# A change to a kernel

A Trainium2 kernel in raw Bass. Each change is traced through the code before it is run; then its result is given, and at the end why.

## The inputs

From the reference program:

~~~python
kernel_name = 'mk_metaformer_d1_conv_nchw256_r4_d8863b'
~~~

The reference program's inputs, by name, type and shape:

~~~text
x: float32 [16, 64, 56, 56]
L0_conv_weight: float32 [64, 64, 3, 3]
L0_conv_bias: float32 [64]
L0_ffn_W_gat: float32 [64, 16]
L0_ffn_att_src: float32 [4, 4]
L0_ffn_att_dst: float32 [4, 4]
L0_ffn_b_gat: float32 [16]
L0_ffn_ln_gamma: float32 [16]
L0_ffn_ln_beta: float32 [16]
L0_ffn_W1: float32 [4, 64, 128]
L0_ffn_b1: float32 [4, 128]
L0_ffn_W2: float32 [4, 128, 64]
L0_ffn_b2: float32 [4, 64]
L0_ffn_edge_index: int32 [2, 262144]
~~~

## The kernel

This version passes the check below. Parts that the changes do not touch are left out, as marked.

~~~python
from contextlib import ExitStack, contextmanager
import concourse.bass as bass
from concourse import mybir
F32 = mybir.dt.float32
BF16 = mybir.dt.bfloat16
F16 = mybir.dt.float16
I32 = mybir.dt.int32
U32 = mybir.dt.uint32
U16 = mybir.dt.uint16
ALU = mybir.AluOpType
ACT = mybir.ActivationFunctionType
AX = mybir.AxisListType
P = 128
B, CH, HGT, WID = 16, 64, 56, 56
# ... lines 15 to 23 left out
PARTS = 2
# ... lines 25 to 36 left out
QUAD = P // CHUNKS
# ... lines 38 to 43 left out
HEADS, DIM = 4, 4
# ... lines 45 to 47 left out
BLK = 1024
BLK_BITS, LO_BITS = 10, 7
HI = BLK // P
NB = M // BLK
# ... lines 52 to 57 stand in the diff
RUN = 4
RUN_BITS = 2
FIELDS = 2
CODE_LOW, CODE_SIGN = 1 << 10, 15
CODE_HALF = M // 2
# ... lines 63 to 68 stand in the diff
PARTS_U = P // RUN_ROWS
UG = 8
# ... lines 71 to 75 left out
NG = -(-MAX_UNITS // UG)
# ... lines 77 to 79 left out
ID_W = -(-NG * UG // P)
PLACES = NG * UG
ALL_PLACES = PLACES + SG * RUN_COLS * P // RUN_ROWS
assert 1 << RUN_BITS == RUN and 1 << UNIT_RUN_BITS == RUN_ROWS and PARTS_U * U == RUN
BLKS = NB + 1
TWIN = 64
RANK_STEPS = 2 * NB
# ... lines 87 to 89 left out
EXPERTS, HID = 4, 128
HALF_BLK = BLK // 2
PIECE = 64
ROOT_BITS = 0x5F3759DF
PIECES = BLK // PIECE
IMAGE_PIECES = HGT * WID // PIECE
IMAGE_MUL, IMAGE_SHIFT = 1338, 16
# ... lines 97 to 113 left out
        self.sem, self.base, self.k = sem, 0, 0
# ... lines 115 to 117 left out
def link(eng, instr, sig):
    instr.then_inc(sig.sem, 1)
    sig.k += 1
    eng.wait_ge(sig.sem, sig.value)
# ... lines 122 to 128 left out
        sig.base, sig.k = (i - start) * per_trip + first, 0
        yield i
        assert sig.k == per_trip, sig.k
    sig.base, sig.k = first + (stop - start) * per_trip, 0
def build(nc, x, conv_w, conv_b, w_gat, att_src, att_dst, b_gat, ln_g, ln_b, w1, b1, w2, b2, edges, out):
    ctx = ExitStack()
    with ctx:
        def sb(name, shape, dt=F32):
            return ctx.enter_context(nc.sbuf_tensor(name, shape, dt))
        def sems(names):
            return {n: ctx.enter_context(nc.semaphore(n)) for n in names.split()}
# ... lines 140 to 152 left out
        ones = sb("ones", [P, P])
# ... lines 154 to 157 left out
        lane = sb("lane", [P, P])
        unit_no = sb("unit_no", [P, ID_W])
# ... lines 160 to 162 left out
        scratch_i = sb("scratch_i", [P, P], I32)
# ... lines 164 to 172 left out
        earlier = sb("earlier", [P, EXPERTS, EXPERTS])
        lane_no = sb("lane_no", [P, 1])
        order_i = sb("order_i", [P, NB], I32)
        piece_i = sb("piece_i", [P, NB * 2 * PIECES], I32)
        fold = sb("fold", [P, CH])
        thin = sb("thin", [P, QUAD])
        fan = sb("fan", [P, P])
        A = ctx.enter_context(nc.psum_tensor("A", [P, 4, 512], F32))
        C = ctx.enter_context(nc.psum_tensor("C", [P, 4, 512], F32))
        with ExitStack() as ph:
            def tb(name, shape, dt=F32):
                return ph.enter_context(nc.sbuf_tensor(name, shape, dt))
# ... lines 185 to 190 left out
            X, D = [], []
# ... lines 192 to 206 left out
            rec = tb("rec", [P, ECOLS // STEP, FIELDS, STEP], F16)
            blk_h = tb("blk_h", [P, ECOLS], BF16)
# ... lines 209 to 256 stand in the diff
                "conv_done summed mean2_ready centred2 squared2 var2_ready deviated2 rstd2_ready rstd2_spread tokens_ready "
                "projected rows_ready rows_stored sp_turns pool_turns "
# ... lines 259 to 365 left out
            def _(pool):
# ... lines 367 to 371 left out
                link(pool, pool.affine_select(out=ident[:], in_=ident[:], compare_op=ALU.not_equal, fill=1.0, base=0,
                                              pattern=[[-1, P]], channel_multiplier=1), step)
# ... lines 374 to 376 left out
                for r in range(2):
                    link(pool, pool.affine_select(out=fold[:], in_=fold[:], compare_op=ALU.not_equal, fill=1.0, base=-r * CH,
                                                  pattern=[[-1, CH]], channel_multiplier=1), step)
                link(pool, pool.tensor_copy(twin_h[:], fold[:]), step)
                link(pool, pool.memset(upto[:], -1.0), step)
                link(pool, pool.affine_select(out=upto[:], in_=upto[:], compare_op=ALU.is_gt, fill=0.0, base=1,
                                              pattern=[[-1, P]], channel_multiplier=1), step)
# ... lines 384 to 395 left out
                for c in range(CHUNKS):
                    for h in range(2):
                        link(pool, pool.affine_select(out=fan[:, h * CH:(h + 1) * CH], in_=fan[:, h * CH:(h + 1) * CH], compare_op=ALU.not_equal, fill=1.0,
                                                      base=-(c * QUAD + h), pattern=[[0, CH]], channel_multiplier=1), step)
                link(pool, pool.memset(eps_c[:], 1e-6), step)
                link(pool, pool.memset(eps_t[:], 1e-5), step)
                for k in range(2):
# ... lines 403 to 410 stand in the diff
                link(pool, pool.memset(earlier[:], 0.0), step)
                link(pool, pool.affine_select(out=earlier[:], in_=earlier[:], compare_op=ALU.is_ge, fill=1.0, base=0,
                                              pattern=[[-1, EXPERTS], [1, EXPERTS]], channel_multiplier=0), step)
                link(pool, pool.iota(scratch_i[:, 0:1], pattern=[[0, 1]], base=0, channel_multiplier=1), step)
                link(pool, pool.tensor_copy(lane_no[:], scratch_i[:, 0:1]), step)
                pool.memset(scratch_i[:], 0).then_inc(s["const_ready"], 1)
                n = PLACES * RUN * FIELDS // 8
                for k in range(8):
                    pool.dma_start(edge_d.rearrange("(p n) e -> p (n e)", p=RUN_ROWS)[:, k * n:(k + 1) * n], zeros_h[0:RUN_ROWS, 0:n].bitcast(F16)).then_inc(s["pads_written"], 16)
# ... lines 420 to 429 left out
            def part_of(u):
                b, part = u // PARTS, u % PARTS
                return b, b % 2, slice(part * PART_CHUNKS, (part + 1) * PART_CHUNKS), part
            def part_mean(pe, u):
                b, k, cs, part = part_of(u)
# ... lines 435 to 487 left out
            def _(pe):
                pe.wait_ge(s["rank_const"], 2)
                for b in range(NB):
                    pe.wait_ge(s["masks_ready"], b + 1)
                    for c in range(4):
                        mm = pe.matmul(C[:, c, :], tally[:, TWIN - 1 - b:TWIN - 1 - b + P], mask_h[:, b % 2, c * PSUM_COLS:(c + 1) * PSUM_COLS],
                                       start=(b == 0), stop=(b == NB - 1))
# ... lines 495 to 513 stand in the diff
                        mm = pe.matmul(C[:, k, 0:FIELDS * SLOT_COLS], hot_lo[:, j, t // LINE, :, t % LINE], fields[:, t // LINE, :, t % LINE],
                                       start=(j == 0 and t == 0), stop=(j == 1 and t == STEP - 1))
                    if part != 0:
                        mm.then_inc(s["step_sums"], 1)
                pe.wait_ge(s["base_ready"], 1)
                part_mean(pe, 0)
                for u in range(UNITS):
# ... lines 521 to 525 left out
                    part_spread(pe, u)
# ... lines 527 to 532 stand in the diff
                with pe.Fori(1, SG // 4) as i:
# ... lines 534 to 554 left out
                def image_pair(i, last=False):
                    for k in range(2):
                        b, g = i * 2 + k, i * 2 + k + SG // 2 + 1
                        sorts = not (last and k == 1)
# ... lines 559 to 565 stand in the diff
                        mm.then_inc(s["var2_ready"], 1)
                        if sorts:
                            sort_step(g, 1 - k, 0, 1)
# ... lines 569 to 585 left out
            def _(act):
# ... lines 587 to 589 left out
                def group_out(i, k):
# ... lines 591 to 593 left out
                    act.copy(run_slots[:, k].rearrange("p c v -> p v c"),
                             C[:, k, 0:FIELDS * SLOT_COLS].rearrange("p (v c) -> p v c", v=FIELDS)).then_inc(s["group_out"], 1)
                def deviations(eps, k, ready):
                    act.activation(dev[:].rearrange("p j h -> p (j h)"), C[0:TOK, k, VAR_AT:VAR_AT + 2 * TOK_TILES], ACT.Sqrt, bias=eps[0:TOK]).then_inc(ready, 1)
                def part_squares(u):
                    b, k, cs, part = part_of(u)
                    act.wait_ge(s["centred"], u + 1)
                    act.activation(S[:, cs], D[k][:, cs], ACT.Square).then_inc(s["squared"], 1)
                def part_deviations(u):
                    b, k, cs, part = part_of(u)
# ... lines 604 to 619 stand in the diff
                    if not (isinstance(b, int) and b == 0):
                        act.wait_ge(s["rows_stored"], b * 32)
                    act.copy(rows[:].rearrange("p (k j) f -> p k (j f)", k=2), C[0:TOK, 2:4, 0:14 * ROW]).then_inc(s["rows_ready"], 1)
                def image_pair(i, last=False):
                    for k in range(2):
                        b = i * 2 + k
                        act.wait_ge(s["centred2"], b + 1)
# ... lines 627 to 632 stand in the diff
                image_pair(0)
# ... lines 634 to 637 left out
            def _(dve):
                step = Signal(s["vstep"])
                def L(instr):
                    link(dve, instr, step)
                dve.wait_ge(s["edges_loaded"], 32)
                field_i = run[:].bitcast(I32)
# ... lines 644 to 651 left out
                L(dve.tensor_scalar(rec[:, :, 1, :], by_step, float(P), None, ALU.add))
                dve.engine_nop().then_inc(s["fields_ready"], 1)
                for b in range(NB):
# ... lines 655 to 738 stand in the diff
                        dve.wait_ge(s["ranks_taken"], b * 2 - 2)
                    dve.tensor_scalar(mask_h[:, b % 2], blk_h[:], float(b), None, ALU.is_equal).then_inc(s["masks_ready"], 1)
                def take(q):
# ... lines 742 to 744 left out
                    dve.wait_ge(s["masks_ready"], NB + b + 1)
                    dve.wait_ge(s["rank_ready"], q + 1)
# ... lines 747 to 751 left out
                def one_hot_step(i, k, j, which=None):
# ... lines 753 to 762 left out
                    if which != 0:
                        L(dve.tensor_tensor(hot_col, lanes(SLOT_COLS), over(slot_col[:, cols], SLOT_COLS), ALU.is_equal))
                def spread_step(i, k, j):
                    for v in range(FIELDS):
# ... lines 767 to 786 stand in the diff
                    L(dve.tensor_reduce(gmax[:, 0:n], vals, AX.X, ALU.max, apply_absolute_value=True))
# ... lines 788 to 825 left out
                def part_scale(u):
                    b, k, cs, part = part_of(u)
# ... lines 828 to 854 left out
                def quantise_and_sort(i, k):
# ... lines 856 to 861 stand in the diff
                    quantise_and_sort(0, k)
                with rolled(dve, 1, QCHUNKS // 2, step, 2 * (9 + SORT_LINKS)) as i:
# ... lines 864 to 866 left out
                def image_pair(i, last=False):
                    for k in range(2):
                        b, at = i * 2 + k, (i + SG // 4 + k, 1 - k)
                        sorts = not (last and k == 1)
                        if sorts:
                            one_hot_step(*at, 0)
                        dve.wait_ge(s["conv_done"], b + 1)
# ... lines 874 to 879 stand in the diff
                        dve.wait_ge(s["mean2_ready"], b + 1)
                        if not (isinstance(i, int) and i == 0):
                            dve.wait_ge(s[f"t_stored{k}"], i * 32)
                        dve.tensor_tensor(D[k], X[k], A[:, :, 0:CHUNK], ALU.subtract).then_inc(s["centred2"], 1)
# ... lines 884 to 896 left out
        with ExitStack() as ph:
            def tb(name, shape, dt=F32):
                return ph.enter_context(nc.sbuf_tensor(name, shape, dt))
# ... lines 900 to 903 left out
            nb = tb("nb", [P, NQ, HEADS])
# ... lines 905 to 935 left out
            one_2 = tb("one", [P, 2 * HI, 2])
# ... lines 937 to 947 stand in the diff
            x_loaded = [ctx.enter_context(nc.semaphore(f"x1_loaded{k}")) for k in range(X_BUFS)]
# ... lines 949 to 975 left out
            def _(sp):
# ... lines 977 to 987 left out
                def load_block(j):
                    q = block_at(sp, j)
                    if j >= 2:
                        sp.wait_ge(s["hidden"], (j - 1) * EXPERTS)
                    for h in range(2):
                        sp.dma_start(T[h * CH:(h + 1) * CH, j % 2].rearrange("c (q l) -> c q l", l=P),
                                     t_d.rearrange("c (q l) -> c q l", l=P)[:, bass.ds(q + h * (HI // 2), HI // 2), :]).then_inc(t_loaded[j % 2], 16)
                    if j >= X_BUFS:
                        sp.wait_ge(x_out[j % X_BUFS], j // X_BUFS * PIECES * 16)
                    for h in range(2):
                        sp.dma_start(X1[h * CH:(h + 1) * CH, j % X_BUFS].rearrange("c (q l) -> c q l", l=P),
# ... lines 999 to 1004 stand in the diff
                    rows = nc.values_load_multi_w_load_instructions(
                        piece_i[0:1, j * 2 * PIECES + PIECES:(j + 1) * 2 * PIECES], engines=[sp.engine], min_val=0, max_val=HGT * WID // PIECE - 1,
                        skip_runtime_bounds_check_because="pieces of an image, a remainder")[1]
                    sp.wait_ge(s["weighted"], (j + 1) * EXPERTS)
                    for p in range(PIECES):
                        h, at = p // (PIECES // 2), p % (PIECES // 2) * PIECE
                        sp.dma_start(out_pieces[bass.ds(places[p], 1), bass.ds(rows[p], 1)].rearrange("b k c n -> (b k c) n"),
                                     X1[h * CH:(h + 1) * CH, j % X_BUFS, at:at + PIECE]).then_inc(x_out[j % X_BUFS], 16)
# ... lines 1013 to 1190 left out
                def down(j, e):
                    v = j * EXPERTS + e
                    pe.wait_ge(s["gelu_ready"], v + 1)
                    if v:
                        pe.wait_ge(s["expert_out"], v)
                    for h in range(2):
                        mm = pe.matmul(A[h * CH:(h + 1) * CH, 2, :], w2s[:, e, :], hid[:, h, :], start=True, stop=True)
                    mm.then_inc(s["expert_done"], 1)
                    if e == 0:
                        pe.wait_ge(s["gate_ready"], j + 1)
                    if v:
                        pe.wait_ge(s["weighted"], v)
                    for q in range(HI // 2):
                        for h in range(2):
                            mm = pe.matmul(A[h * CH:(h + 1) * CH, 3, q * P:(q + 1) * P], gate[:, j % 4, h * (HI // 2) + q, e:e + 1].broadcast_to([P, CH]),
                                           ident[:], start=True, stop=True)
                    mm.then_inc(s["gate_spread"], 1)
# ... lines 1208 to 1232 left out
            def _(dve):
                step = Signal(s["vstep2"])
                def L(instr):
                    link(dve, instr, step)
# ... lines 1237 to 1331 left out
                def choose(c):
# ... lines 1333 to 1368 left out
                    dve.tensor_tensor(logit, stat, wide(one[:, :, 0:1], EXPERTS), ALU.subtract).then_inc(s["exp_in"], 1)
# ... lines 1370 to 1382 left out
                    for k, j in enumerate(CHOICES[c]):
                        rows = slice(k * HI, (k + 1) * HI)
                        if j >= 4:
                            dve.wait_ge(s["gate_spread"], (j - 3) * EXPERTS)
                        dve.tensor_tensor(gate[:, j % 4], rank[:, rows], one[:, rows, 1:2].broadcast_to([P, HI, EXPERTS]), ALU.mult).then_inc(s["gate_ready"], 1)
                def weigh_expert(j, e):
# ... lines 1389 to 1392 left out
                    dve.wait_ge(s["gate_spread"], v + 1)
                    dve.wait_ge(s["expert_out"], v + 1)
# ... lines 1395 to 1400 stand in the diff
                for g in range(NG):
                    late_steps = steps_due(g - 1)[1:2] if g else []
# ... lines 1403 to 1414 left out
                    for j, e in steps_due(g)[0:1]:
# ... lines 1416 to 1421 stand in the diff
        'L0_ffn_ln_gamma', 'L0_ffn_ln_beta', 'L0_ffn_W1', 'L0_ffn_b1', 'L0_ffn_W2', 'L0_ffn_b2', 'L0_ffn_edge_index']
# ... lines 1423 to 1436 left out
~~~

## The check

Each version is built for the chip and then run in the instruction-level simulator with its race detector on. The run must end, and the outputs must be finite and agree with the reference within bounds. A version can fail by a data race, a semaphore race, a deadlock, NaN or inf, wrong values, a read of memory that it has not written, or a refusal by the build. The simulator fills memory that was never written with NaN and refuses most reads of bytes that still belong to an earlier tile. The race detector takes semaphore waits and drains, with what follows from them, as order. Queue order serves between TensorE's matmuls and transposes, except in the row-tile case below; on another engine it does not order a compute instruction's write after an earlier compute instruction's read, whatever the distance. It also counts as data races, when nothing orders them, two engines on one PSUM bank and 32-partition quadrant, reads included; two matmuls from different row tiles of one tiling mode into one bank and quadrant; and two Pool instructions in which different Q7 cores both read or both write the same 16 partitions, the cores being counted from each operand's start partition. A wait on an engine's compute instruction covers its earlier compute instructions. Most reads of SBUF or PSUM bytes last written under another tensor's name are refused, padding included.

## Change 1, to the kernel above

~~~diff
--- before.py
+++ after.py
@@ -52,6 +52,7 @@
 NQ = M // P
 SORT_TILES = 64
 SG = ECOLS // SORT_TILES
+PLACE_AT = 256
 STEP = 32
 LINE = 4
 LINES = STEP // LINE
@@ -63,6 +64,8 @@
 assert CODE_LOW + CODE_HALF < 0x7C00
 RUN_COLS = -(-((P * SORT_TILES + NB * (RUN - 1)) // RUN) // P)
 SLOT_COLS = RUN_COLS * RUN
+RUN_MID = RUN_COLS * P // 2
+assert RUN_MID <= 2048
 U = 2
 UNIT_RUN_BITS = 6
 RUN_ROWS = U * P // RUN
@@ -209,48 +212,50 @@
             mask_h = tb("mask_h", [P, 2, ECOLS], BF16)
             base_h = tb("base_h", [P, ECOLS], BF16)
             group_tot = tb("group_tot", [P, SG])
-            group_base = tb("group_base", [P, SG])
             dev1 = tb("dev1", [PTOK, PARTS, PTOK_TILES, 2])
             rstd1 = tb("rstd1", [PTOK, PARTS, PTOK_TILES, 2])
             zeros_h = tb("zeros_h", [P, SG * NB], BF16)
-            keep = tb("keep", [P, SG, BLKS], BF16)
+            tri = tb("tri", [TWIN, P])
+            dif = tb("dif", [TWIN, TWIN])
+            run_row = tb("run_row", [TWIN, RUN_COLS * P], F16)
+            stepped = tb("stepped", [TWIN, RUN_COLS * P], BF16)
+            delta_h = tb("delta_h", [TWIN, SG, 3], BF16)
+            delta_f = tb("delta_f", [TWIN, 2, SG])
+            blk_no = tb("blk_no", [P, 1])
+            junk_t = tb("junk_t", [P, SG])
+            off_t = tb("off_t", [P, 2])
+            runs_i = tb("runs_i", [P, SG], I32)
+            runs_t = tb("runs_t", [P, SG])
+            thru_t = tb("thru_t", [P, SG])
+            shift_t = tb("shift_t", [P, SG])
+            bias_t = tb("bias_t", [P, SG + 1])
+            units_t = tb("units_t", [P, 1], I32)
+            key_t = tb("key_t", [P, 5])
+            fewer = tb("fewer", [P, 2, NB])
+            diag = tb("diag", [NB, 3, NB])
+            rows_b = tb("rows_b", [P, 3, NB])
             inj = tb("inj", [P, ECOLS])
             run = tb("run", [P, ECOLS])
             pos = tb("pos", [P, ECOLS])
             slot_lo, slot_col = (inj[:].bitcast(F16)[:, k * ECOLS:(k + 1) * ECOLS] for k in range(2))
             lane_h = tb("lane_h", [P, P, LINE], F16)
-            local = tb("local", [P, SG, BLKS])
-            delta = tb("delta", [P, SG, BLKS])
             flat_count = tb("flat_count", [P, NB * SG])
             hot_lo = tb("hot_lo", [P, 2, LINES, P, LINE], F16)
             hot_col = flat_count[:].bitcast(F16)[:, 0:SLOT_COLS * STEP].rearrange("p (n c t) -> p n c t", n=LINES, t=LINE)
             wide_rec = tb("wide_rec", [P, 2, LINES, FIELDS, SLOT_COLS, LINE], F16)
-            table = wide_rec[:].rearrange("p b n v c t -> p (b n v c t)").bitcast(F32)
-            flat_runs, flat_before = (table[:, k * NB * SG:(k + 1) * NB * SG] for k in range(2))
-            count, runs, before = (t.rearrange("p (b g) -> p b g", b=NB) for t in (flat_count[:], flat_runs, flat_before))
             table_g = hot_lo[:].rearrange("p b n l t -> p (b n l t)").bitcast(F32)
-            runs_g, shift_g = (table_g[:, k * BLKS * SG:(k + 1) * BLKS * SG].rearrange("p (g b) -> p g b", g=SG) for k in range(2))
-            units_i = tb("units_i", [P, NB], I32)
-            units_b = tb("units_b", [P, NB])
-            end_b = tb("end_b", [P, NB])
-            start_b = tb("start_b", [P, NB])
             run_no = tb("run_no", [P, RUN_COLS])
-            reached = tb("reached", [P, RUN_COLS, BLKS])
             place = tb("place", [P, RUN_COLS])
             place_i = tb("place_i", [P, RUN_COLS], I32)
             place_p = tb("place_p", [P, RUN_COLS], I32)
             slots = tb("slots", [P, 2, RUN_COLS], U32)
             run_slots = tb("run_slots", [P, 2, SLOT_COLS, FIELDS], F16)
             passed = tb("passed", [P, ID_W, NB])
-            rank_b = tb("rank_b", [P, NB])
-            order_b = tb("order_b", [P, NB])
-            rank_n = tb("rank_n", [P, NB * PIECES])
-            smaller = table_g[:, 0:NB * NB].rearrange("p (a b) -> p a b", b=NB)
-            gone = table_g[:, NB * NB:NB * NB + ID_W * NB].rearrange("p (n b) -> p n b", b=NB)
+            gone = table_g[:, 0:ID_W * NB].rearrange("p (n b) -> p n b", b=NB)
             unit_blk = tb("unit_blk", [P, ID_W])
             unit_blk_i = tb("unit_blk_i", [P, ID_W], I32)
             s = sems(
-                "const_ready rank_const masks_ready masks_counted base_ready rank_ready ranks_taken weights_loaded edges_loaded vstep pstep counted prefix_ready blocks_ready blk_stored "
+                "const_ready rank_const masks_ready masks_counted base_ready rank_ready ranks_taken keys_ready rows_keyed starts_ready rows_placed shift_ready delta_made delta_ready steps_ready places_ready weights_loaded edges_loaded vstep pstep counted prefix_ready blocks_ready blk_stored "
                 "pads_written xn_pad spread_steps step_sums group_out group_slots "
                 "fields_ready mean_ready centred squared var_ready deviated rstd_ready rstd_spread normed "
                 "quantised w_blocks w_turned w_ready "
@@ -403,8 +408,19 @@
                     link(pool, pool.memset(Q[k][:], 0.0), step)
                 link(pool, pool.memset(cw_bd[:], 0.0), step)
                 link(pool, pool.memset(zeros_h[:], 0.0), step)
-                link(pool, pool.memset(keep[:], 1.0), step)
-                link(pool, pool.memset(keep[:, :, 0:1], 0.0), step)
+                link(pool, pool.memset(tri[:], 1.0), step)
+                for h in range(2):
+                    link(pool, pool.affine_select(out=tri[:, h * TWIN:(h + 1) * TWIN], in_=tri[:, h * TWIN:(h + 1) * TWIN], compare_op=ALU.is_gt, fill=0.0, base=0,
+                                                  pattern=[[1, TWIN]], channel_multiplier=-1), step)
+                link(pool, pool.memset(dif[:], 0.0), step)
+                for less, fill in ((0, 1.0), (1, -1.0)):
+                    link(pool, pool.affine_select(out=dif[:, 0:BLKS], in_=dif[:, 0:BLKS], compare_op=ALU.not_equal, fill=fill, base=less,
+                                                  pattern=[[-1, BLKS]], channel_multiplier=1), step)
+                link(pool, pool.affine_select(out=dif[:, BLKS:BLKS + 1], in_=dif[:, BLKS:BLKS + 1], compare_op=ALU.not_equal, fill=1.0, base=-NB,
+                                              pattern=[[0, 1]], channel_multiplier=1), step)
+                for c in range(RUN_COLS):
+                    link(pool, pool.iota(scratch_i[:], pattern=[[1, P]], base=c * P - RUN_MID, channel_multiplier=0), step)
+                    link(pool, pool.tensor_copy(run_row[:, c * P:(c + 1) * P], scratch_i[0:TWIN, :]), step)
                 link(pool, pool.iota(scratch_i[:, 0:RUN_COLS], pattern=[[P, RUN_COLS]], base=0, channel_multiplier=1), step)
                 link(pool, pool.tensor_copy(run_no[:], scratch_i[:, 0:RUN_COLS]), step)
                 link(pool, pool.tensor_copy(lane_h[:], lane[:].rearrange("p (l k) -> p l k", k=1).broadcast_to([P, P, LINE])), step)
@@ -495,19 +511,30 @@
                     mm.then_inc(s["masks_counted"], 1)
                 pe.wait_ge(s["const_ready"], 1)
                 pe.wait_ge(s["counted"], 1)
-                n = NB * SG // 4
-                for k in range(4):
-                    mm = pe.matmul(A[:, k, 0:n], ones[0:TWIN, :], flat_count[0:TWIN, k * n:(k + 1) * n], start=True, stop=True)
-                mm.then_inc(s["prefix_ready"], 1)
+                pe.matmul(A[:, 0, 0:SG], tri[:], runs_t[0:TWIN, :], start=True, stop=True).then_inc(s["prefix_ready"], 1)
+                pe.wait_ge(s["keys_ready"], 1)
+                pe.matmul(A[:, 1, 0:2 * NB], ones[0:NB, :], diag[:, 0:2, :].rearrange("p k b -> p (k b)"), start=True, stop=True).then_inc(s["rows_keyed"], 1)
+                pe.wait_ge(s["starts_ready"], 1)
+                pe.matmul(A[:, 2, 0:3 * NB], ones[0:NB, :], diag[:].rearrange("p k b -> p (k b)"), start=True, stop=True).then_inc(s["rows_placed"], 1)
+                pe.wait_ge(s["shift_ready"], 1)
+                pe.matmul(A[0:TWIN, 3, 0:SG], dif[:], shift_t[0:TWIN, :], start=True, stop=True).then_inc(s["delta_made"], 1)
                 pe.wait_ge(s["w_blocks"], 1)
                 for t in range(TAPS):
                     mm = pe.transpose(C[:].bitcast(BF16)[:, t // 4, (t % 4) * P:(t % 4 + 1) * P], cw_bd[:, t, :], ident_h[:])
                 mm.then_inc(s["w_turned"], 1)
                 pe.wait_ge(s["w_ready"], 1)
-                def sort_step(g, k, j, part=None):
+                def places(g, k):
+                    pe.wait_ge(s["steps_ready"], g + 1)
+                    for c in range(RUN_COLS):
+                        mm = pe.matmul(C[:, k, PLACE_AT + c * 3:PLACE_AT + (c + 1) * 3], stepped[0:BLKS + 1, c * P:(c + 1) * P],
+                                       delta_h[0:BLKS + 1, bass.ds(g, 1), :].rearrange("p k v -> p (k v)"), start=True, stop=True)
+                    mm.then_inc(s["places_ready"], 1)
+                def sort_step(g, k, j, part=None, ahead=True):
                     if part != 1:
-                        if j == 0 and not (isinstance(g, int) and g < 2):
-                            pe.wait_ge(s["group_out"], g - 1)
+                        if j == 0 and not (isinstance(g, int) and g < 1):
+                            pe.wait_ge(s["group_out"], g)
+                        if j == 0 and ahead:
+                            places(g + 1, 1 - k)
                         pe.wait_ge(s["spread_steps"], (g * 2 + j + 1) * FIELDS)
                     fields = wide_rec[:, j].rearrange("p n v c t -> p n (v c) t")
                     for t in range(STEP) if part is None else range(part * STEP // 2, (part + 1) * STEP // 2):
@@ -527,6 +554,9 @@
                     rank_step(pe, u * 3 + 2)
                 for q in range(UNITS * 3, RANK_STEPS):
                     rank_step(pe, q)
+                pe.wait_ge(s["ranks_taken"], RANK_STEPS)
+                pe.wait_ge(s["delta_ready"], 1)
+                places(0, 0)
                 for k in range(2):
                     for j in range(2):
                         sort_step(k, k, j)
@@ -559,7 +589,7 @@
                         pe.wait_ge(s["summed"], b + 1)
                         mean_of(pe, X[k], s["mean2_ready"])
                         if sorts:
-                            sort_step(g, 1 - k, 0, 0)
+                            sort_step(g, 1 - k, 0, 0, not last)
                         pe.wait_ge(s["squared2"], b + 1)
                         for c in range(CHUNKS):
                             mm = pe.matmul(A[c * QUAD:(c + 1) * QUAD, 0, 0:CHUNK], thin[:], S[:, c, :], start=True, stop=True)
@@ -604,16 +634,26 @@
                     act.wait_ge(s["var_ready"], u + 1)
                     act.activation(dev1[:, part].rearrange("p j h -> p (j h)"), A[0:PTOK, cs.start, CHUNK:CHUNK + 2 * PTOK_TILES], ACT.Sqrt,
                                    bias=eps_c[0:PTOK]).then_inc(s["deviated"], 1)
+                def steps_of(g):
+                    if not (isinstance(g, int) and g == 0):
+                        act.wait_ge(s["places_ready"], g)
+                    act.activation(stepped[0:BLKS + 1, :], run_row[0:BLKS + 1, :], ACT.Sign, bias=bias_t[0:BLKS + 1, bass.ds(g, 1)]).then_inc(s["steps_ready"], 1)
                 part_squares(0)
                 for u in range(UNITS):
                     part_deviations(u)
                     if u + 1 < UNITS:
                         part_squares(u + 1)
+                act.wait_ge(s["delta_ready"], 1)
                 for k in range(2):
+                    steps_of(k)
+                for k in range(2):
+                    steps_of(k + 2)
                     group_out(0, k)
                 with act.Fori(1, SG // 4) as i:
                     for k in range(2):
+                        steps_of(i * 2 + k + 2)
                         group_out(i, k)
+                steps_of(SG // 2 + 2)
                 group_out(SG // 4, 0)
                 def rows_out(b):
                     act.wait_ge(s["projected"], b + 1)
@@ -627,6 +667,8 @@
                         act.activation(S[:], D[k], ACT.Square).then_inc(s["squared2"], 1)
                         act.wait_ge(s["var2_ready"], b + 1)
                         act.activation(std2[:], A[:, 0, 0:CHUNK], ACT.Sqrt, bias=eps_t[:]).then_inc(s["deviated2"], 1)
+                        if not last:
+                            steps_of(b + SG // 2 + 3)
                         if not (last and k == 1):
                             group_out(i + SG // 4 + k, 1 - k)
                         rows_out(b)
@@ -655,84 +697,85 @@
                     if b >= 2:
                         dve.wait_ge(s["masks_counted"], b - 1)
                     dve.tensor_scalar(mask_h[:, b % 2], blk_h[:], float(b), None, ALU.is_equal).then_inc(s["masks_ready"], 1)
+                dve.wait_ge(s["const_ready"], 1)
+                follows = mask_h[:, 0]
+                L(dve.tensor_copy(blk_no[:], lane_no[:]))
+                L(dve.tensor_scalar(blk_no[TWIN:P], lane_no[TWIN:P], -float(TWIN), None, ALU.add))
+                L(dve.tensor_scalar(off_t[:], blk_no[:].broadcast_to([P, 2]), float(NB), None, ALU.subtract))
+                L(dve.tensor_scalar(off_t[:, 0:1], off_t[:, 0:1], 0.0, None, ALU.is_equal))
+                L(dve.tensor_scalar(off_t[:, 1:2], off_t[:, 1:2], 1.0, 8.0 * RUN_MID, ALU.is_equal, ALU.mult))
+                L(dve.tensor_scalar(off_t[:, 1:2], off_t[:, 1:2], RUN_MID + 0.5, None, ALU.add))
+                L(dve.tensor_scalar(junk_t[:], lane[:, 0:SG], float(P * RUN_COLS), float(RUN_ROWS * PLACES), ALU.mult, ALU.add))
+                L(dve.tensor_scalar(junk_t[:], junk_t[:], off_t[:, 0:1], None, ALU.mult))
                 dve.wait_ge(s["masks_counted"], NB)
-                dve.wait_ge(s["const_ready"], 1)
                 counts = C[:].rearrange("p k n -> p (k n)")
                 L(dve.tensor_reduce(group_tot[:], counts.rearrange("p (g t) -> p g t", g=SG), AX.X, ALU.add))
-                dve.tensor_tensor(count[0:TWIN], fold[0:TWIN, 0:NB].rearrange("p (b k) -> p b k", k=1).broadcast_to([TWIN, NB, SG]),
-                                  group_tot[0:TWIN].rearrange("p (k g) -> p k g", k=1).broadcast_to([TWIN, NB, SG]), ALU.mult).then_inc(s["counted"], 1)
-                follows = mask_h[:, 0]
+                L(dve.tensor_scalar(runs_i[:], group_tot[:], float(RUN - 1), None, ALU.add))
+                L(dve.tensor_scalar(runs_i[:], runs_i[:], RUN_BITS, None, ALU.arith_shift_right))
+                dve.tensor_copy(runs_t[:], runs_i[:]).then_inc(s["counted"], 1)
+                dve.wait_ge(s["counted"], 1)
+                L(dve.tensor_tensor_scan(thru_t[:], runs_t[:], zeros_h[:, 0:SG], 0.0, ALU.add, ALU.add))
+                units, key, start, end, rank = (key_t[:, k:k + 1] for k in range(5))
+                L(dve.tensor_scalar(units_t[:], thru_t[:, SG - 1:SG], float(RUN_ROWS - 1), None, ALU.add))
+                L(dve.tensor_scalar(units_t[:], units_t[:], UNIT_RUN_BITS, None, ALU.arith_shift_right))
+                L(dve.tensor_copy(units, units_t[:]))
+                L(dve.scalar_tensor_tensor(out=key, in0=units, scalar=float(TWIN), in1=blk_no[:], op0=ALU.mult, op1=ALU.add))
+                for n, v in enumerate((key, units)):
+                    L(dve.tensor_scalar(diag[:, n, :], fold[0:NB, 0:NB], v[0:NB], None, ALU.mult))
+                dve.engine_nop().then_inc(s["keys_ready"], 1)
                 L(dve.memset(follows, 1.0))
                 L(dve.memset(follows.rearrange("p (g t) -> p g t", g=SG)[:, :, 0:1], 0.0))
                 L(dve.tensor_tensor_scan(inj[:], follows, counts, 0.0, ALU.mult, ALU.add))
-                def banks(t):
-                    return t.rearrange("p (k n) -> p k n", k=4)
-                n = NB * SG // 4
-                runs_i = field_i[:, 0:NB * SG]
+                dve.wait_ge(s["rows_keyed"], 1)
+                L(dve.tensor_scalar(fewer[:, 0], A[:, 1, 0:NB], key, None, ALU.is_lt))
+                L(dve.tensor_tensor(fewer[:, 1], fewer[:, 0], A[:, 1, NB:2 * NB], ALU.mult))
+                L(dve.tensor_reduce(rank, fewer[:, 0], AX.X, ALU.add))
+                L(dve.tensor_reduce(start, fewer[:, 1], AX.X, ALU.add))
+                L(dve.tensor_tensor(end, start, units, ALU.add))
+                L(dve.tensor_scalar(diag[:, 0, :], lane[0:NB, 0:NB], rank[0:NB], None, ALU.is_equal))
+                L(dve.tensor_scalar(diag[:, 0, :], diag[:, 0, :], blk_no[0:NB], None, ALU.mult))
+                for n, v in ((1, start), (2, end)):
+                    L(dve.tensor_scalar(diag[:, n, :], fold[0:NB, 0:NB], v[0:NB], None, ALU.mult))
+                dve.engine_nop().then_inc(s["starts_ready"], 1)
                 dve.wait_ge(s["prefix_ready"], 1)
-                L(dve.tensor_scalar(banks(runs_i), A[:, :, 0:n], float(RUN - 1), None, ALU.add))
-                L(dve.tensor_scalar(runs_i, runs_i, RUN_BITS, None, ALU.arith_shift_right))
-                L(dve.tensor_copy(flat_runs, runs_i))
-                L(dve.tensor_tensor_scan(flat_before, flat_runs, zeros_h[:], 0.0, ALU.add, ALU.add))
-                L(dve.tensor_tensor(flat_before, flat_before, flat_runs, ALU.subtract))
-                L(dve.tensor_reduce(start_b[:], runs, AX.X, ALU.add))
-                L(dve.tensor_scalar(units_i[:], start_b[:], float(RUN_ROWS - 1), None, ALU.add))
-                L(dve.tensor_scalar(units_i[:], units_i[:], UNIT_RUN_BITS, None, ALU.arith_shift_right))
-                L(dve.tensor_copy(units_b[:], units_i[:]))
+                local = A[:, 0, 0:SG]
+                L(dve.tensor_scalar(start, start, float(RUN_ROWS), None, ALU.mult))
+                L(dve.tensor_tensor(shift_t[:], thru_t[:], runs_t[:], ALU.subtract))
+                L(dve.tensor_tensor(shift_t[:], shift_t[:], junk_t[:], ALU.add))
+                L(dve.tensor_scalar(shift_t[:], shift_t[:], start, None, ALU.add))
+                dve.tensor_tensor(shift_t[:], shift_t[:], local, ALU.subtract).then_inc(s["shift_ready"], 1)
+                L(dve.memset(bias_t[:, SG:SG + 1], 0.0))
+                L(dve.tensor_scalar(bias_t[:, 0:SG], local, -1.0, None, ALU.mult))
+                L(dve.tensor_scalar(bias_t[:, 0:SG], bias_t[:, 0:SG], off_t[:, 1:2], None, ALU.add))
+                base_i = inj[:].bitcast(I32)
+                by_tile = inj[:].rearrange("p (g t) -> p g t", g=SG)
+                L(dve.scalar_tensor_tensor(out=base_i.rearrange("p (g t) -> p g t", g=SG),
+                                           in0=local.rearrange("p (g k) -> p g k", k=1).broadcast_to([P, SG, SORT_TILES]),
+                                           scalar=float(RUN), in1=by_tile, op0=ALU.mult, op1=ALU.add))
+                L(dve.tensor_scalar(base_i[0:TWIN], base_i[0:TWIN], (1 << 14) - TWIN, None, ALU.bitwise_and))
+                L(dve.tensor_scalar(base_i[TWIN:P], base_i[TWIN:P], TWIN - 1, None, ALU.bitwise_and))
+                L(dve.tensor_copy(base_h[:], base_i))
+                dve.wait_ge(s["rows_placed"], 1)
+                L(dve.tensor_copy(rows_b[:].rearrange("p k b -> p (k b)"), A[:, 2, 0:3 * NB]))
+                dve.wait_ge(s["delta_made"], 1)
+                L(dve.tensor_copy(delta_h[:, :, 0], A[0:TWIN, 3, 0:SG]))
+                L(dve.tensor_tensor(delta_f[:, 0], A[0:TWIN, 3, 0:SG], delta_h[:, :, 0], ALU.subtract))
+                L(dve.tensor_copy(delta_h[:, :, 1], delta_f[:, 0]))
+                L(dve.tensor_tensor(delta_f[:, 1], delta_f[:, 0], delta_h[:, :, 1], ALU.subtract))
+                dve.tensor_copy(delta_h[:, :, 2], delta_f[:, 1]).then_inc(s["delta_ready"], 1)
+                dve.engine_nop().then_inc(s["base_ready"], 1)
                 def across(v, n):
                     return v.rearrange("p (k b) -> p k b", k=1).broadcast_to([P, n, NB])
                 def down(v, n):
                     return v.rearrange("p (b k) -> p b k", k=1).broadcast_to([P, n, NB])
-                L(dve.scalar_tensor_tensor(out=end_b[:], in0=units_b[:], scalar=float(TWIN), in1=lane[:, 0:NB], op0=ALU.mult, op1=ALU.add))
-                L(dve.tensor_tensor(smaller, across(end_b[:], NB), down(end_b[:], NB), ALU.is_lt))
-                L(dve.tensor_reduce(rank_b[:], smaller, AX.X, ALU.add))
-                L(dve.tensor_tensor(smaller, smaller, across(units_b[:], NB), ALU.mult))
-                L(dve.tensor_reduce(start_b[:], smaller, AX.X, ALU.add))
-                L(dve.tensor_tensor(end_b[:], start_b[:], units_b[:], ALU.add))
-                L(dve.tensor_tensor(smaller, across(rank_b[:], NB), down(lane[:, 0:NB], NB), ALU.is_equal))
-                L(dve.tensor_tensor(smaller, smaller, across(lane[:, 0:NB], NB), ALU.mult))
-                L(dve.tensor_reduce(order_b[:], smaller, AX.X, ALU.add))
-                L(dve.tensor_scalar(order_i[:], order_b[:], float(HI), None, ALU.mult))
-                pieces = piece_i[:].rearrange("p (b v n) -> p b v n", v=2, n=PIECES)
-                image, place_in = pieces[:, :, 0, :], pieces[:, :, 1, :]
-                number = rank_n[:].rearrange("p (b n) -> p b n", n=PIECES)
-                L(dve.tensor_scalar(rank_b[:], order_b[:], float(PIECES), None, ALU.mult))
-                L(dve.tensor_tensor(number, rank_b[:].rearrange("p (b k) -> p b k", k=1).broadcast_to([P, NB, PIECES]),
-                                    lane[:, 0:PIECES].rearrange("p (k n) -> p k n", k=1).broadcast_to([P, NB, PIECES]), ALU.add))
-                L(dve.tensor_scalar(image, number, float(IMAGE_MUL), None, ALU.mult))
-                L(dve.tensor_scalar(image, image, IMAGE_SHIFT, None, ALU.arith_shift_right))
-                L(dve.scalar_tensor_tensor(out=place_in, in0=image, scalar=float(-IMAGE_PIECES), in1=number, op0=ALU.mult, op1=ALU.add))
-                L(dve.tensor_tensor(passed[:], across(start_b[:], ID_W), down(unit_no[:], ID_W), ALU.is_le))
-                L(dve.tensor_tensor(gone, across(end_b[:], ID_W), down(unit_no[:], ID_W), ALU.is_le))
+                L(dve.tensor_scalar(order_i[:], rows_b[:, 0], float(HI), None, ALU.mult))
+                L(dve.tensor_tensor(passed[:], across(rows_b[:, 1], ID_W), down(unit_no[:], ID_W), ALU.is_le))
+                L(dve.tensor_tensor(gone, across(rows_b[:, 2], ID_W), down(unit_no[:], ID_W), ALU.is_le))
                 L(dve.tensor_tensor(passed[:], passed[:], gone, ALU.subtract))
                 L(dve.tensor_tensor(passed[:], passed[:], across(lane[:, 0:NB], ID_W), ALU.mult))
                 L(dve.tensor_reduce(unit_blk[:], passed[:], AX.X, ALU.add))
                 L(dve.tensor_scalar(unit_blk_i[:], unit_blk[:], float(HI), None, ALU.mult))
                 dve.engine_nop().then_inc(s["blocks_ready"], 1)
-                L(dve.tensor_scalar(start_b[:], start_b[:], float(RUN_ROWS), None, ALU.mult))
-                L(dve.tensor_tensor(start_b[:], start_b[:], before[:, :, 0], ALU.subtract))
-                L(dve.tensor_tensor(shift_g[:, :, 0:NB].rearrange("p g b -> p b g"), before,
-                                    start_b[:].rearrange("p (b k) -> p b k", k=1).broadcast_to([P, NB, SG]), ALU.add))
-                L(dve.tensor_scalar(shift_g[:, :, NB], lane[:, 0:SG], float(P * RUN_COLS), float(RUN_ROWS * PLACES), ALU.mult, ALU.add))
-                L(dve.tensor_copy(runs_g[:, :, 0:NB], runs.rearrange("p b g -> p g b")))
-                L(dve.memset(runs_g[:, :, NB:BLKS], 0.0))
-                L(dve.tensor_tensor_scan(local[:].rearrange("p g b -> p (g b)"), keep[:].rearrange("p g b -> p (g b)"),
-                                         runs_g.rearrange("p g b -> p (g b)"), 0.0, ALU.mult, ALU.add))
-                L(dve.tensor_tensor(local[:], local[:], runs_g, ALU.subtract))
-                L(dve.tensor_tensor(shift_g, shift_g, local[:], ALU.subtract))
-                L(dve.tensor_copy(delta[:, :, 0:1], shift_g[:, :, 0:1]))
-                L(dve.tensor_tensor(delta[:, :, 1:BLKS], shift_g[:, :, 1:BLKS], shift_g[:, :, 0:NB], ALU.subtract))
-                mine = runs_g[:, :, 0:NB]
-                L(dve.tensor_tensor(mine, local[:, :, 0:NB], fold[:, 0:NB].rearrange("p (k b) -> p k b", k=1).broadcast_to([P, SG, NB]), ALU.mult))
-                L(dve.tensor_reduce(group_base[:], mine, AX.X, ALU.add))
-                base_i = inj[:].bitcast(I32)
-                by_tile = inj[:].rearrange("p (g t) -> p g t", g=SG)
-                L(dve.scalar_tensor_tensor(out=base_i.rearrange("p (g t) -> p g t", g=SG),
-                                           in0=group_base[:].rearrange("p (g k) -> p g k", k=1).broadcast_to([P, SG, SORT_TILES]),
-                                           scalar=float(RUN), in1=by_tile, op0=ALU.mult, op1=ALU.add))
-                L(dve.tensor_scalar(base_i[0:TWIN], base_i[0:TWIN], (1 << 14) - TWIN, None, ALU.bitwise_and))
-                L(dve.tensor_scalar(base_i[TWIN:P], base_i[TWIN:P], TWIN - 1, None, ALU.bitwise_and))
-                dve.tensor_copy(base_h[:], base_i).then_inc(s["base_ready"], 1)
                 L(dve.memset(pos[:], 0.0))
                 def mark(b):
                     if b >= 2:
@@ -767,20 +810,18 @@
                         dve.tensor_tensor(wide_rec[:, j, :, v], hot_col,
                                           rec[:, bass.ds(i * 4 + k * 2 + j, 1), v, :].rearrange("p k (n c t) -> p (k n) c t", c=1, t=LINE).broadcast_to([P, LINES, SLOT_COLS, LINE]),
                                           ALU.mult).then_inc(s["spread_steps"], 1)
+                def take_places(i, k):
+                    dve.wait_ge(s["places_ready"], i * 2 + k + 1)
+                    L(dve.tensor_reduce(place[:], C[:, k, PLACE_AT:PLACE_AT + 3 * RUN_COLS].rearrange("p (c v) -> p c v", v=3), AX.X, ALU.add))
                 def group_places(i, k):
-                    here = bass.ds(i * 2 + k, 1)
-                    L(dve.tensor_tensor(reached[:], local[:, here, :].broadcast_to([P, RUN_COLS, BLKS]),
-                                        run_no[:].rearrange("p (c k) -> p c k", k=1).broadcast_to([P, RUN_COLS, BLKS]), ALU.is_le))
-                    L(dve.tensor_tensor(reached[:], reached[:], delta[:, here, :].broadcast_to([P, RUN_COLS, BLKS]), ALU.mult))
-                    L(dve.tensor_reduce(place[:], reached[:], AX.X, ALU.add))
-                    L(dve.tensor_tensor(place_i[:], place[:], run_no[:], ALU.add))
+                    L(dve.scalar_tensor_tensor(out=place_i[:], in0=place[:], scalar=0.5, in1=run_no[:], op0=ALU.mult, op1=ALU.add))
                     L(dve.tensor_scalar(place_p[:], place_i[:], RUN_ROWS - 1, None, ALU.bitwise_and))
                     L(dve.tensor_scalar(place_i[:], place_i[:], UNIT_RUN_BITS, None, ALU.arith_shift_right))
                     if not (isinstance(i, int) and i == 0):
                         dve.wait_ge(sent[k], i * (RUN_COLS * 16))
                     dve.scalar_tensor_tensor(out=slots[:, k, :].bitcast(I32), in0=place_p[:], scalar=float(ALL_PLACES), in1=place_i[:],
                                              op0=ALU.mult, op1=ALU.add).then_inc(s["group_slots"], 1)
-                SORT_LINKS = 2 * 2 + 6
+                SORT_LINKS = 2 * 2 + 4
                 def quantise(vals, whole, quant, n):
                     def wide(v):
                         return v.rearrange("p (n k) -> p n k", k=1).broadcast_to([P, n, GROUP])
@@ -856,6 +897,8 @@
                     quantise_chunk(i, k)
                     for j in range(2):
                         one_hot_step(i, k, j)
+                        if j == 0:
+                            take_places(i, k)
                         spread_step(i, k, j)
                     group_places(i, k)
                 for k in range(2):
@@ -874,6 +917,7 @@
                         dve.scalar_tensor_tensor(out=X[k], in0=A[:, :, 0:CHUNK], scalar=cbias[:], in1=X[k],
                                                  op0=ALU.add, op1=ALU.add).then_inc(s["summed"], 1)
                         if sorts:
+                            take_places(*at)
                             spread_step(*at, 0)
                             dve.wait_ge(s["spread_steps"], (at[0] * 2 + at[1]) * 2 * FIELDS + FIELDS)
                             one_hot_step(*at, 1, 0)
@@ -937,11 +981,13 @@
             root_2 = tb("root", [P, 2 * HI, 2])
             beats_2 = tb("beats", [P, 2, 2 * HI, EXPERTS, EXPERTS])
             rank_2 = tb("rank", [P, 2 * HI, EXPERTS])
+            numbers = nb[:].rearrange("p q f -> p (q f)")[:, 0:NB * PIECES]
+            numbers_b = nb[:].rearrange("p q f -> p (q f)")[:, NB * PIECES:NB * (PIECES + 1)]
             beta = tb("beta", [P, EXPERTS])
             s = sems(
                 "nodes_loaded sorted_loaded src_ready pair_added vstep2 gaps_ready raw_fast raw_ready amax_rows amax_turned amax_diag amax_spread src_gaps dst_gaps damp_ready factors_ready "
                 "table_stored nodes_read lo_ready lo_turns lo_copied lo_stored lo_hot_ready lane_gaps lo_less_ready lo_gap_ready lo_hot_t_ready picked_ready picked_read rows_used "
-                "spread_ready scattered exp_in exp_ready gate_ready gate_spread hidden gelu_ready expert_done expert_out weighted "
+                "spread_ready scattered pieces_ready exp_in exp_ready gate_ready gate_spread hidden gelu_ready expert_done expert_out weighted "
             )
             lo_loaded = [ctx.enter_context(nc.semaphore(f"lo_loaded{k}")) for k in range(LO_BUFS)]
             t_loaded = [ctx.enter_context(nc.semaphore(f"t_loaded{k}")) for k in range(2)]
@@ -999,6 +1045,8 @@
                                      x1_d.rearrange("c (q l) -> c q l", l=P)[:, bass.ds(q + h * (HI // 2), HI // 2), :]).then_inc(x_loaded[j % X_BUFS], 16)
                 out_pieces = out.rearrange("b c r w -> b c (r w)").rearrange("b c (k n) -> b k c n", n=PIECE)
                 def store_block(j):
+                    if j == 0:
+                        sp.wait_ge(s["pieces_ready"], 1)
                     places = nc.values_load_multi_w_load_instructions(
                         piece_i[0:1, j * 2 * PIECES:j * 2 * PIECES + PIECES], engines=[sp.engine], min_val=0, max_val=B - 1,
                         skip_runtime_bounds_check_because="images of the pieces of a block of the table")[1]
@@ -1395,6 +1443,18 @@
                     L(dve.tensor_tensor(A[:, 3, :], plain[:, v % 2], A[:, 3, :], ALU.mult))
                     dve.tensor_tensor(mixed, mixed, A[:, 3, :], ALU.add).then_inc(s["weighted"], 1)
                     dve.wait_ge(s["weighted"], v + 1)
+                def number_pieces():
+                    pieces = piece_i[:].rearrange("p (b v n) -> p b v n", v=2, n=PIECES)
+                    image, place_in = pieces[:, :, 0, :], pieces[:, :, 1, :]
+                    number = numbers.rearrange("p (b n) -> p b n", n=PIECES)
+                    firsts = numbers_b
+                    L(dve.tensor_scalar(firsts, order_i[:], float(PIECES // HI), None, ALU.mult))
+                    L(dve.tensor_tensor(number, firsts.rearrange("p (b k) -> p b k", k=1).broadcast_to([P, NB, PIECES]),
+                                        lane[:, 0:PIECES].rearrange("p (k n) -> p k n", k=1).broadcast_to([P, NB, PIECES]), ALU.add))
+                    L(dve.tensor_scalar(image, number, float(IMAGE_MUL), None, ALU.mult))
+                    L(dve.tensor_scalar(image, image, IMAGE_SHIFT, None, ALU.arith_shift_right))
+                    L(dve.scalar_tensor_tensor(out=place_in, in0=image, scalar=float(-IMAGE_PIECES), in1=number, op0=ALU.mult, op1=ALU.add))
+                    dve.engine_nop().then_inc(s["pieces_ready"], 1)
                 pick_damp(0)
                 weigh(0)
                 spread_out(0)
@@ -1416,6 +1476,8 @@
                         weigh_expert(j, e)
                     for c in gates_due(g):
                         choose(c)
+                    if g == 2:
+                        number_pieces()
                 for j, e in steps_due(NG - 1)[1:2] + steps_due(NG):
                     weigh_expert(j, e)
 _INS = ['x', 'L0_conv_weight', 'L0_conv_bias', 'L0_ffn_W_gat', 'L0_ffn_att_src', 'L0_ffn_att_dst', 'L0_ffn_b_gat',
~~~

### Trace

1. Hunks in order.
- Constants: `PLACE_AT = 256`, `RUN_MID`.
- Buffers: `keep`, `local`, `delta`, `reached`, `group_base`, `rank_n` and others go. `tri`, `dif`, `run_row`, `stepped`, `delta_h`, `bias_t`, `diag`, `rows_b` and others come, with nine semaphores.
- Pool: builds `tri`, `dif`, `run_row`.
- PE: four small matmuls into A banks 0 to 3, `places` into C bank k columns 256 up, a tighter `group_out` wait.
- ACT: `steps_of`.
- DVE: block bases and ranks with partition = block; `take_places`; shorter `group_places`; `SORT_LINKS` 10 to 8.
- Second phase: `number_pieces` on `nb`, and `pieces_ready` for SP.

2. Sizes. M = 16·56·56 = 50176, NB = 49, BLKS = 50. `RUN_COLS` = ceil(2084/128) = 17, so SLOT_COLS = 68 and RUN_MID = 1088. The four C banks are scanned into `inj [P, ECOLS]`, so ECOLS = 2048 and SG = 32. Group sums use C columns 0:136 and places use 256:307, so one 512-column bank holds both without overlap. `run_row` spans -1088 to 1087, exact in F16.
Space: `local` and `delta` free 6400 bytes each, besides `keep`, `reached` and `rank_n`. `run_row` and `stepped` add 4352 each, and the rest is small. The total shrinks.

3. Are the constants right? `tri` keeps 1 where j - k > 0 in each 64-column half, so A[m, 0, g] sums runs of the blocks below m mod 64, on both twins. Rows 49 to 63 have zero counts, and (0+3)>>2 = 0, so row 49 carries the group total. `dif` has 1 at m = k and -1 at m = k+1 for m below 50; column 50 takes row 49. The outputs are d_m = shift_m - shift_(m-1), and row 50 = shift_49.

4. Does the sign trick give the place? `bias_t` = -local + 1088.5, so Sign sees r - local + 0.5, which is never zero. Row 50 adds 8·1088, which exceeds any total of at most 2176, so its sign is +1. The sum is (2·shift_b - shift_49) + shift_49 = 2·shift_b. `scalar=0.5` and `run_no` = c·128 + p then give shift_b + run, as before. `delta_h` splits into three bf16 parts, 24 bits, enough for shifts of a few hundred thousand. The result is exact.

5. The rank side. `diag` rows 0:49 summed through `ones[0:NB, :]` spread keys and units onto all partitions. `fewer[:, 0]` is keys < own key, and its sums give rank and start. Row 49 has key 49; only blocks with zero units could be below it, so its start is 0 and its shift is junk - total, matching the removed `shift_g[:, :, NB]`. The second `diag` puts block k at column rank[k], so `rows_b[:, 0]` is the order. DVE rewrites `diag` only after `dve.wait_ge(s["rows_keyed"], 1)`, which closes the write against PE's read.

6. First reads and banks in the prologue. `lane_no`, `run_row`, `tri`, `dif` and `zeros_h` are Pool writes before the `const_ready` increment, which DVE and PE wait for. `group_tot` is read after `masks_counted` reaches NB. PE's chain is prefix, rows_keyed, rows_placed, delta_made into banks 0, 1, 2, 3; DVE reads each bank after its own semaphore, so no bank is shared in time. `w_turned` transposes overwrite C after `shift_ready`, which follows the `inj` scan of `counts`. The conv side touches A only after `base_ready`, now incremented after the last A read. Each wait's producer precedes it without a cycle.

7. `base_h` on rows 49 to 63 and 113 to 127 now holds a masked total instead of a pure scan value. Is that harmful? It is finite, at most about 8400, and masked to 8 significant bits or fewer. The lines of `rank_step` are left out; a one-hot selection of row b would multiply it by zero. Printed lines show no fault.

8. Does `places` race with group sums? At `sort_step(g, k, 0)` PE waits for `group_out` ≥ g, so ACT has read groups 0 to g-1, and group g-1 was in bank 1-k. `places(g + 1, 1 - k)` then writes that bank. DVE's earlier `take_places` for g-1 was linked before that group's `spread_steps`, on which PE already waited. The PSUM page of the Trainium skill says a first matmul clears bits across its whole bank; here bank 1-k has no open accumulation. Then group g in bank k starts only after `spread_steps`, which follows the linked `take_places(g)`. No same-bank overlap remains. Before `places(0, 0)`, `ranks_taken` at RANK_STEPS covers the rank readers.

9. Does the chain deadlock? Start: `steps_of(0)` has no wait; `steps_of(1)` needs places_ready 1, from `places(0, 0)`. `steps_of(2)` needs 2, from `places(1, 1)` inside sort 0, which needs steps_ready 2: present. `steps_of(3)` needs `places(2, 0)` in sort 1, which needs `group_out` 1, done just before. Middle, i = 7, k = 1: `steps_of(17)` needs places(16) in sort 15, which needs group_out 15: groups 0 to 14 are out. Then `steps_of(18)`, then group 16 out.
Image b = 0: sort 17 issues places(18), needing steps_ready 19 (step 18 done) and group_out 17 (done). ACT then `steps_of(19)`. Image b = 13: sort 30 issues places(31); `steps_of(32)` reads column SG, written by `L(dve.memset(bias_t[:, SG:SG + 1], 0.0))`. Last pair: sort 31 has ahead false, and no steps follow. The chain ends cleanly.

10. `stepped` is a single buffer. `act.wait_ge(s["places_ready"], g)` means the matmuls of g-1 have finished reading before Sign rewrites it, and PE waits for steps_ready g+1. ACT's inputs come after `delta_ready`, which orders `bias_t`, and `run_row` through DVE's wait on `const_ready`.

11. Link counts. Old `group_places` had six links. Now `take_places` has one and `group_places` three, which is 4, so `SORT_LINKS` = 8 agrees. The image loop's count stands in lines left out.

12. Operands. Narrow outputs of the new instructions go to SBUF only; PSUM gets fp32 matmuls from them. `fewer[:, 1]` takes one PSUM tensor, and `local` is one PSUM input beside SBUF `inj`. In the matmul of `stepped` and `delta_h` both are bf16. The pointer bias at `bass.ds(g, 1)` is fp32 [51, 1]; the Trainium skill allows a per-partition pointer bias and does not say anything against a register offset.

13. `number_pieces`: order_i·(16//8) gives order·16, as before. `nb` has 392·4 = 1568 columns, and 784 + 49 = 833 fit. `firsts` and `number` are written before being read. Is `nb` dead at g == 2, on every engine? Its users stand in lines left out, so this cannot be closed, only left as a risk. SP's `pieces_ready` wait precedes the first load of `piece_i`, and DVE reaches g == 2 without needing an output store, as far as printed lines show: at most two expert steps per g come earlier.

14. Weighing. No printed line yields a fault. The riskiest new access is `places` into a bank shared in turn with ACT and DVE, closed by `pe.wait_ge(s["group_out"], g)` and by the linked `take_places` before `spread_step`. The residual doubt is `nb` reuse and the register-offset bias. The forecast is that the version passes.

Verdict before the run: it passes the check (chance of passing: 77 in 100).

### Result

The version passed the check. It also gave the right result on a Trainium2 chip.

## Why change 1 passed

A near version failed with a data race:

~~~text
PsumBankConflict: PSUM bank conflict (core 0): PE WRITE(C) and the earlier DVE READ(C) both use PSUM bank 4, partitions 0-31, and nothing orders them: the earlier instruction is DVE instruction #383 and engine PE is only synchronized with DVE instructions through #382.
Prior Instruction I-5202 : DVE CopyPredicated wait:S[ranks_taken]>=95 out=[dt.float32@pos_set:[[2048, 128], [1, 1024]]] in=[dt.uint16@mask_h_set:[[4096, 128], [1, 1024]], dt.float32@C_set:[[2048, 128], [1, 1024]]]  update:S[ranks_taken]++1
[cut]
~~~

From that version to this one (the hunks that bear on the fault; 8 others are left out):

~~~diff
--- before.py
+++ after.py
@@ -524,15 +524,16 @@
                 mm.then_inc(s["w_turned"], 1)
                 pe.wait_ge(s["w_ready"], 1)
-                def sort_step(g, k, j, part=None):
+                def places(g, k):
+                    pe.wait_ge(s["steps_ready"], g + 1)
+                    for c in range(RUN_COLS):
+                        mm = pe.matmul(C[:, k, PLACE_AT + c * 3:PLACE_AT + (c + 1) * 3], stepped[0:BLKS + 1, c * P:(c + 1) * P],
+                                       delta_h[0:BLKS + 1, bass.ds(g, 1), :].rearrange("p k v -> p (k v)"), start=True, stop=True)
+                    mm.then_inc(s["places_ready"], 1)
+                def sort_step(g, k, j, part=None, ahead=True):
                     if part != 1:
-                        if j == 0:
-                            if not (isinstance(g, int) and g < 2):
-                                pe.wait_ge(s["group_out"], g - 1)
-                                pe.wait_ge(s["group_slots"], g - 1)
-                            pe.wait_ge(s["steps_ready"], g + 1)
-                            for c in range(RUN_COLS):
-                                mm = pe.matmul(C[:, k, PLACE_AT + c * 3:PLACE_AT + (c + 1) * 3], stepped[0:BLKS + 1, c * P:(c + 1) * P],
-                                               delta_h[0:BLKS + 1, bass.ds(g, 1), :].rearrange("p k v -> p (k v)"), start=True, stop=True)
-                            mm.then_inc(s["places_ready"], 1)
+                        if j == 0 and not (isinstance(g, int) and g < 1):
+                            pe.wait_ge(s["group_out"], g)
+                        if j == 0 and ahead:
+                            places(g + 1, 1 - k)
                         pe.wait_ge(s["spread_steps"], (g * 2 + j + 1) * FIELDS)
                     fields = wide_rec[:, j].rearrange("p n v c t -> p n (v c) t")
@@ -554,4 +555,7 @@
                 for q in range(UNITS * 3, RANK_STEPS):
                     rank_step(pe, q)
+                pe.wait_ge(s["ranks_taken"], RANK_STEPS)
+                pe.wait_ge(s["delta_ready"], 1)
+                places(0, 0)
                 for k in range(2):
                     for j in range(2):
~~~

The easiest place to break is the hand-over of C from ranking to sorting. DVE's rank steps read C; `places(0, 0)` then writes `C[:, k, PLACE_AT + c * 3:...]`, the bank with k = 0. The inputs of that write, `steps_ready` and `delta_ready`, are made from data finished before `mark` and `take` run, so neither has to cover the last rank readers. This version puts `pe.wait_ge(s["ranks_taken"], RANK_STEPS)` ahead of it; RANK_STEPS is 2·49 = 98.

For groups 0 and 1 the near version's `sort_step` issued its place matmuls after `pe.wait_ge(s["steps_ready"], g + 1)` only, before the `spread_steps` wait. The message names DVE instruction I-5202, a CopyPredicated reading C and incrementing `ranks_taken`, in PSUM bank 4, with PE ordered only through #382 and the reader #383. The message does not print the PE write; in the printed lines the first PE write to that bank after the rank steps is the first place matmul. In the kernel before the change, the first sort write to C came after the `spread_steps` wait, and on DVE those increments follow the rank steps.

Later groups hold by `pe.wait_ge(s["group_out"], g)` and by the linked `take_places` ahead of `spread_step`. The deciding rule, two engines on one bank and quadrant with nothing ordering them, comes from the check and the message; the PSUM page describes the same collision on trn2.

The trace in hindsight. The forecast was right. Step 8 decided it: "`ranks_taken` at RANK_STEPS covers the rank readers" closes exactly the pair of the near version's message, though step 14 ranks the later bank sharing above it. The recount agrees: 4·2·17 = 136, 256 + 51 = 307, 49·16 + 49 = 833, and one link plus three makes four. Step 13 rested on left-out lines for the last uses of `nb`, step 7 on those of `rank_step`, and step 11 on the image loop's count. The run settles these for the check, and so does it the register-offset bias of step 12; the chip run gave the right result too.

To carry over. When matmuls into a PSUM bank are issued earlier than before, list the last readers and writers of that bank on every other engine, and check that a wait ahead of the first early write covers them; the semaphore that delivers the matmul's inputs need not.
